# A change to a kernel

A Trainium2 kernel in raw Bass. Each change is traced through the code before it is run; then its result is given, and at the end why.

## The inputs

The reference program's inputs, by name, type and shape:

~~~text
x: float32 [6250, 64]
src: int32 [206250]
dst: int32 [206250]
edge_attr_64: float32 [206250, 64]
L0_gnn_u: float32 [16, 32]
L0_gnn_W1: float32 [128, 128]
L0_gnn_b1: float32 [128]
L0_gnn_W2: float32 [128, 128]
L0_gnn_b2: float32 [128]
L0_gnn_Wa: float32 [128, 224]
L0_gnn_ba: float32 [128]
L0_gnn_Wb: float32 [64, 128]
L0_gnn_bb: float32 [64]
~~~

## The kernel

This version passes the check below. Parts that the changes do not touch are left out, as marked.

~~~python
import concourse.bass as bass
from concourse import mybir
from contextlib import ExitStack
N, E, D, H, DU = 6250, 206250, 64, 128, 32
P = 128
TILE = 128
TPG = 4
GE = TILE * TPG
RING = 8
NG = -(-E // GE)
NT = NG * TPG
PAIRS = -(-NG // 2)
WIN = 64
GPP = 4
RB = -(-N // (P * 2)) * 2
NROWS = P * RB
RU = -(-N // P)
# ... lines 18 to 24 stand in the diff
NACC = 3
ZLEAD = 4
# ... lines 27 to 33 stand in the diff
def chunk_rows(c0, c1):
    return RCH * c0, min(RCH * c1, RB)
def kept_rows(c0, c1):
    return RCH * c0, min(RCH * c1, RU)
LAST_SORTED = 386
NBIN = RU
LO = P
BA = 7
CAP = 4
OVER = 60
PLACES = NBIN * CAP
HEAD = P - OVER
PW = 2 * P
# ... lines 47 to 57 stand in the diff
UNIT_RING, SPARE = 3, 3
TAIL_LAG, TAIL_LEAD = 5, 1
# ... lines 60 to 64 left out
BINNED = [g for g in range(NG) if is_sorted(g)]
PLAIN_NO = {g: n for n, g in enumerate(PLAIN)}
BINNED_NO = {g: n for n, g in enumerate(BINNED)}
NH = len(BINNED)
NV = NH // 2
BLOCKS = [BINNED[k:k + BLOCK] for k in range(0, NH, BLOCK)]
# ... lines 71 to 83 left out
    table, used, n = {}, [0] * NSETS, 0
# ... lines 85 to 96 left out
def unit_steps():
    at = {}
# ... lines 99 to 105 left out
    for q in range(UNITS):
        s = firsts[-1] + (q if q < alone else alone + (q - alone) // 2)
        at.setdefault(s, []).append((len(BLOCKS) - 1, q))
# ... lines 109 to 116 stand in the diff
LOADS_AT = {}
for at, units in sorted(UNITS_AT.items()):
    for k, q in units:
# ... lines 120 to 129 left out
    return sum(len(u) for at, u in UNITS_AT.items() if at <= s)
def arrived(m):
    parts = {n: unit_bins(q)[1] for (_, q), n in UNIT_NO.items()}
    return sum(parts[n] for n in users(m))
# ... lines 134 to 140 stand in the diff
    ACT = mybir.ActivationFunctionType
    AX = mybir.AxisListType
    ds = bass.ds
    table = nc.dram_tensor("p_table", (NROWS, H), f32, kind="Internal").ap()
    sums = [nc.dram_tensor(f"sums{k}", (NROWS, C), f32, kind="Internal").ap() for k in range(NSETS)]
    rows_src = nc.dram_tensor("rows_src", (P * GPP, GE), u16, kind="Internal").ap()
    rows_dst = nc.dram_tensor("rows_dst", (P, GPP * GE), u8, kind="Internal").ap()
    slots = nc.dram_tensor("slots", (NH, PLACES, TPG * W), f32, kind="Internal").ap()
    ctx = ExitStack()
    with ctx:
        def sb(name, shape, dt):
            return ctx.enter_context(nc.sbuf_tensor(name, shape, dt))
        def sem(name):
            return ctx.enter_context(nc.semaphore(name))
        x_sb = sb("x_sb", [P, RB, D], f32)
        h_sb = sb("h_sb", [P, RB, D], f32)
# ... lines 157 to 162 left out
        RW = GPP * GE
# ... lines 164 to 167 left out
        SQ = RB * D
        regA = sb("regA", [P, max(2 * RW + SQ, o3)], f32)
        src_ri = regA[:, 0:RW].bitcast(i32).rearrange("p (b e) -> p b e", e=GE)
        dst_ri = regA[:, RW:2 * RW].bitcast(i32).rearrange("p (b e) -> p b e", e=GE)
        sq = regA[:, 2 * RW:2 * RW + SQ].rearrange("p (r f) -> p r f", f=D)
# ... lines 173 to 175 left out
        X = regA[:, o2:o3].rearrange("p (s t f) -> p s t f", s=GRING, f=H)
        SA = regA[:, 0:NACC * NSETS * KC].rearrange("p (s k c) -> p s k c", s=NACC, k=NSETS)
        regB = sb("regB", [P, max(RB * H, NBIN * C)], f32)
        p_sb = regB[:, 0:RB * H].rearrange("p (r f) -> p r f", f=H)
# ... lines 180 to 182 left out
        def parts():
            at = [0]
            def take(width):
                at[0] += width
                assert at[0] <= WC
# ... lines 188 to 198 stand in the diff
        slot_sb = take(4 * TPG * W).rearrange("p (s h t c) -> p s h t c", s=2, h=2, t=TPG)
        BR = take(UNIT_RING * PAIR * TPG * W).rearrange("p (s b t c) -> p s b t c", s=UNIT_RING, b=PAIR, t=TPG)
        oh2 = take(2 * PAIR * TPG * LO).rearrange("p (s b t c) -> p s b t c", s=2, b=PAIR, t=TPG)
        take = parts()
# ... lines 203 to 208 left out
        take = parts()
# ... lines 210 to 213 left out
        zT = take(2 * GE).rearrange("p (s e) -> p s e", s=2)
        binF = sb("binF", [P, NS], f32)
# ... lines 216 to 222 stand in the diff
        toscrap = sb("toscrap", [P, NT], f32)
        base = sb("base", [1, P * GPP], i32)
        L = sb("L", [P, RING, H], f32)
        h1 = sb("h1", [P, 2, GE], f32)
# ... lines 227 to 234 left out
        over = sb("over", [P, 2, 2 * TPG - 1], bf16)
# ... lines 236 to 238 left out
        V = sb("V", [P, 2, W], f32)
# ... lines 240 to 246 left out
        prefix = sb("prefix", [P, P], bf16)
        bins = sb("bins", [P, NBIN], f32)
# ... lines 249 to 259 stand in the diff
        onesf = sb("onesf", [P, P], f32)
        onesb = sb("onesb", [P, P], bf16)
        winrow = sb("winrow", [P, 1], f32)
        oh_row = sb("oh_row", [P, 1], f32)
        scrapc = sb("scrapc", [P, 1], f32)
        epsc = sb("epsc", [P, 1], f32)
        midc = sb("midc", [P, 4], f32)
        w1x = sb("w1x", [P, 2, H], f32)
        w2 = sb("w2", [H, H], f32)
        wax = sb("wax", [P, 2, H], f32)
        waa = sb("waa", [H, H], f32)
# ... lines 271 to 277 stand in the diff
        bbb = sb("bbb", [P, D], f32)
        stat = sb("stat", [P, 5, RB], f32)
        viol = sb("viol", [P, 6], f32)
        mode = sb("mode", [1, 1], i32)
        rc = sb("rc", [P, 2, RCH], f32)
        bank = ctx.enter_context(nc.psum_tensor("bank", [P, 8, 512], f32))
# ... lines 284 to 289 left out
        def psL1(s):
            return bank[:, 2 + s, :]
        def psL2(s):
            return bank[:, 4 + s, :]
        psSum = bank[:, 6:8, 0:2 * W]
        def psSlot(t):
# ... lines 296 to 302 stand in the diff
        dst_cols_in = sem("dst_cols_in")
        base_in = sem("base_in")
        w1_in = sem("w1_in")
# ... lines 306 to 311 stand in the diff
        dve_step = sem("dve_step")
        act_step = sem("act_step")
        ln_centred = sem("ln_centred")
        ln_squared = sem("ln_squared")
        ln_var = sem("ln_var")
        ln_std = sem("ln_std")
        h_ready = sem("h_ready")
        hT_psum = sem("hT_psum")
        hT_ready = sem("hT_ready")
        p_psum = sem("p_psum")
        p_ready = sem("p_ready")
        table_stored = sem("table_stored")
        far_ready = sem("far_ready")
        viol_sum = sem("viol_sum")
        mode_ready = sem("mode_ready")
        src16_ready = sem("src16_ready")
        rows_stored = sem("rows_stored")
        dstR_ready = sem("dstR_ready")
        dst8_ready = sem("dst8_ready")
        srcF_ready = sem("srcF_ready")
        toscrap_ready = sem("toscrap_ready")
        seedable = sem("seedable")
        seeded = sem("seeded")
        xbb_ready = sem("xbb_ready")
        zb_psum = sem("zb_psum")
        biasz_ready = sem("biasz_ready")
        ea_in = [sem(f"ea_in{q}") for q in range(4)]
        win_in = [sem(f"win_in{q}") for q in range(RING)]
# ... lines 340 to 345 left out
        l1_done = sem("l1_done")
        h1_ready = sem("h1_ready")
# ... lines 348 to 377 left out
        unit_done = sem("unit_done")
# ... lines 379 to 391 stand in the diff
        gS_ready = sem("gS_ready")
# ... lines 393 to 403 left out
        def wait(eng, s, value):
            if value > 0:
                eng.wait_ge(s, value)
# ... lines 407 to 414 left out
                eng.wait_ge(slot_done, TPG * (BINNED_NO[g] + 1))
# ... lines 416 to 476 stand in the diff
                            sp.wait_ge(mask_ready, PLAIN_NO[ROW_PAIRS[m - 2][-1]] + 1)
                        r = src_row(s) // 2 * 2
                        sp.dma_start(sB[:, m % 2, :, :].rearrange("p i e -> p (i e)"), rows_src[r:r + 2, :].rearrange("(a i) e -> a (i e)", a=1).broadcast_to([P, 2 * GE])).then_inc(sB_in[m % 2], 16)
# ... lines 480 to 514 left out
            for c in range(NCH + OLAG):
# ... lines 516 to 520 left out
                if c >= OLAG:
                    n = c - OLAG
                    sp.wait_ge(o_ready, n + 1)
                    r0, r1 = kept_rows(n, n + 1)
                    sp.dma_start(out_v[:, r0:r1, :], o_sb[:, r0:r1, :]).then_inc(stored, 16)
# ... lines 526 to 543 stand in the diff
            nc.gpsimd.iota(lows[:, :, :], [[1, PAIR], [NBIN, LO]], base=0, channel_multiplier=0, allow_small_or_imprecise_dtypes=True).then_inc(consts, 1)
            nc.gpsimd.iota(weight[:, :].bitcast(i32), [[0, 1]], base=TOP, channel_multiplier=-(1 << 23)).then_inc(consts, 1)
            pool.wait_ge(consts, CONSTS)
            nc.gpsimd.tensor_scalar(weight25[:, :], weight[:, :], 2.5, None, ALU.mult).then_inc(consts, 1)
            nc.gpsimd.tensor_copy(h2[:, :, :, C], weight[:, :].unsqueeze(2).broadcast_to([P, 2, TPG])).then_inc(consts, 1)
            nc.gpsimd.affine_select(out=ident[:, :], in_=ident[:, :], compare_op=ALU.not_equal, fill=1.0, base=0,
                                    pattern=[[-1, P]], channel_multiplier=1).then_inc(consts, 1)
            nc.gpsimd.affine_select(out=tri[:, :], in_=tri[:, :], compare_op=ALU.is_ge, fill=0.0, base=0,
# ... lines 552 to 595 stand in the diff
            pool.reg_load(nought, zeros[0:1, 0:1].bitcast(i32))
            pool.reg_add(bound, nought, NROWS - 1)
            last_row = pool.alloc_register("last_row")
            pool.reg_add(last_row, nought, NROWS - 1)
            def gather(n):
                s = n % GRING
                wait(pool, gathered[s], 16 * TPG * (n // GRING))
# ... lines 603 to 682 left out
            with pool.If(general == 1):
                pool.wait_ge(rows_stored, 32)
                for s in range(-GLEAD, NG + VLAG):
# ... lines 686 to 733 stand in the diff
                if t == 0:
                    wait(act, slot_out[n % 2], 32 * (n // 2))
                    wait(act, vpre_ready, n - 1)
                nc.scalar.activation(slot_sb[:, n % 2, :, t, :], psSlot(t), ACT.Copy).then_inc(slot_ready, 1)
            def seed(g):
# ... lines 739 to 745 stand in the diff
            for s in range(STEPS):
# ... lines 747 to 753 stand in the diff
                    act.wait_ge(sum_done, n + 1)
# ... lines 755 to 757 left out
                    nc.scalar.activation(scat[:, n % 4, :, :].rearrange("p (a t) c -> p a (t c)", a=2), psSum, ACT.Copy).then_inc(scat_ready, 1)
# ... lines 759 to 797 left out
        def _(dve):
            VE = nc.vector
            count = [0]
            def link(ins):
                count[0] += 1
                ins.then_inc(dve_step, 1)
                dve.wait_ge(dve_step, count[0])
            half = (WIN - 1) / 2
            VE.memset(zeros[:, :], 0.0).then_inc(zeroed, 1)
# ... lines 807 to 867 stand in the diff
                row = over[:, k, 0:TPG].copy()
                return bass.AP(row.tensor, row.offset, [list(row.ap[0]), [1, TPG], [1, TPG - 1]])
# ... lines 870 to 879 left out
            for s in range(-3, STEPS + 1):
# ... lines 881 to 951 left out
                for k, q in UNITS_AT.get(s + 1, ()):
# ... lines 953 to 955 left out
                    wait(dve, unit_done, m - 1)
                    for i in range(nb):
                        made = VE.scalar_tensor_tensor(out=oh2[0:rows, m % 2, i, :, :], in0=loaded(m)[0:rows, i, :, C:W].broadcast_to([rows, TPG, LO]), scalar=-float(b),
# ... lines 959 to 965 stand in the diff
                if c < NCH:
# ... lines 967 to 980 left out
                if c >= 3:
# ... lines 982 to 984 left out
                    VE.tensor_tensor(o_sb[:, r0:r1, :], bank[:, 4 + n % 2, 0:(r1 - r0) * D].rearrange("p (r f) -> p r f", f=D),
                                    x_sb[:, r0:r1, :], ALU.add).then_inc(o_ready, 1)
        @block.tensor
# ... lines 988 to 997 stand in the diff
                        pe.wait_ge(hT_ready, c - 1)
                    r0, r1 = chunk_rows(c, c + 1)
                    for q in range((r1 - r0) // 2):
                        r = r0 + 2 * q
                        last = T.transpose(bank[:, c % 2, q * P:(q + 1) * P], h_sb[:, r:r + 2, :].rearrange("p r f -> p (r f)"), ident[:, :])
                    last.then_inc(hT_psum, 1)
                if c >= 1:
                    n = c - 1
                    pe.wait_ge(hT_ready, n + 1)
                    if n >= 2:
                        pe.wait_ge(p_ready, n - 1)
                    r0, r1 = chunk_rows(n, n + 1)
# ... lines 1010 to 1040 stand in the diff
                elif is_sorted(g):
                    pe.wait_ge(slot_ready, TPG * (BINNED_NO[g] + 1))
            def free_row(s):
                wait(pe, vmask_ready, sum(1 for g in BINNED if closes(g) and g <= s - VBC - 1))
# ... lines 1045 to 1224 left out
~~~

## The check

Each version is built for the chip and then run in the instruction-level simulator with its race detector on. The run must end, and the outputs must be finite and agree with the reference within bounds. A version can fail by a data race, a semaphore race, a deadlock, NaN or inf, wrong values, a read of memory that it has not written, or a refusal by the build. The simulator fills memory that was never written with NaN and refuses most reads of bytes that still belong to an earlier tile. The race detector takes semaphore waits and drains, with what follows from them, as order. Queue order serves between TensorE's matmuls and transposes, except in the row-tile case below; on another engine it does not order a compute instruction's write after an earlier compute instruction's read, whatever the distance. It also counts as data races, when nothing orders them, two engines on one PSUM bank and 32-partition quadrant, reads included; two matmuls from different row tiles of one tiling mode into one bank and quadrant; and two Pool instructions in which different Q7 cores both read or both write the same 16 partitions, the cores being counted from each operand's start partition. A wait on an engine's compute instruction covers its earlier compute instructions. Most reads of SBUF or PSUM bytes last written under another tensor's name are refused, padding included.

## Change 1, to the kernel above

~~~diff
--- before.py
+++ after.py
@@ -18,7 +18,7 @@
 NKEPT = P * RU
 RCH = 4
 NCH = -(-RB // RCH)
-HALVES = [(0, 7), (7, NCH)]
+PIECES = [(0, 4), (4, 8), (8, NCH)]
 C = H + 1
 SCRAP = N
 GRING, GLEAD = 4, 3
@@ -27,7 +27,7 @@
 OLAG = 8
 NSETS = 4
 ZQ = 5
-ZFIRST, ZMID = 9, 2
+ZEARLY, ZFIRST, ZMID = 4, 9, 2
 ZAFTER = (0, 1, 1, 1, 1, 1, 2, 2)
 EPS = 1e-5
 assert ZFIRST + ZMID + sum(ZAFTER) == ZQ * NSETS and NG <= P * GPP and N + P < NROWS and N + WIN <= NROWS
@@ -47,11 +47,17 @@
 W = C + 1
 BLOCK = 32
 QLAG, VPRE, VREAD, VBC, VMASK, VSUM, VLAG = 6, 3, 7, 6, 7, 8, 5
-ODD = 208
+ODD = 196
 NS = ODD * TPG
-NTP = 2 * NS
 PACK = 16
 NPACK = NS // PACK
+WIDE = PACK * BA
+ROUNDS = [[(0, 4), (4, 5)]] + [[(a, a + 4), (a + 4, a + 8)] for a in range(5, 45, 8)] + [[(45, 49)]]
+PARTS = [part for parts in ROUNDS for part in parts]
+EARLY = 3
+DIGITS_AT = (0, PACK * ROUNDS[EARLY][0][0], NS)
+OVER_ROWS = len(PARTS) * (PACK // TPG)
+HOT_DVE = 4
 MAGIC = 12582912.0
 PAIR = 2
 UNITS = -(-NBIN // PAIR)
@@ -109,8 +115,9 @@
     return at
 UNITS_AT = unit_steps()
 STEPS = max(max(UNITS_AT) + TAIL_LEAD + 1, NG + VSUM + 1)
-CONSTS = 17
-DERIVED = 10
+CONSTS = 16
+DERIVED = 6
+MASKED = 7
 TOP = 190 << 23
 XBB_STEP = 200
 UNIT_NO = {kq: n for n, kq in enumerate(kq for s in sorted(UNITS_AT) for kq in UNITS_AT[s])}
@@ -134,7 +141,7 @@
 def unit_bins(q):
     return PAIR * q, min(PAIR, NBIN - PAIR * q)
 assert LO * NBIN == NKEPT >= N and OVER + PLACES == PW and 2 * OVER <= P and NH == 2 * NV and NG + max(VSUM, VLAG) < STEPS and LAST_SORTED <= 2 * ODD
-assert NBIN == BA * BA and PACK * BA <= P and NS % (4 * PACK) == 0 and all(len(units) == 1 for units in UNITS_AT.values() if units[0][0] < len(BLOCKS) - 1)
+assert NBIN == BA * BA and PACK * BA <= P and NS == NPACK * PACK and PARTS[-1][1] == NPACK and 2 * NS <= NT and all(len(units) == 1 for units in UNITS_AT.values() if units[0][0] < len(BLOCKS) - 1)
 def build(nc, x, src_cols, dst_cols, src_rows, dst_rows, ea, u, w1t, b1, w2t, b2, wat, ba, wbt, bb, out):
     f32, bf16, i32, u16, u8 = mybir.dt.float32, mybir.dt.bfloat16, mybir.dt.int32, mybir.dt.uint16, mybir.dt.uint8
     ALU = mybir.AluOpType
@@ -188,11 +195,11 @@
                 return regC[:, at[0] - width:at[0]]
             return take
         take = parts()
-        srcI = take(NTP).bitcast(i32)
+        srcI = take(NT).bitcast(i32)
         quot = take(NS)
-        A1 = take(NS * BA // 2).bitcast(bf16).rearrange("p (a c) -> p a c", c=BA)
-        A2 = take(NS * BA // 2).bitcast(bf16).rearrange("p (a c) -> p a c", c=BA)
-        spill = take(4 * PACK * BA).bitcast(bf16).rearrange("p (s a c) -> p s a c", s=2, a=4)
+        A1 = take(NS * BA // 2).bitcast(bf16).rearrange("p (n c a) -> p n c a", c=BA, a=PACK)
+        A2 = take(NS * BA // 2).bitcast(bf16).rearrange("p (n c a) -> p n c a", c=BA, a=PACK)
+        spill = take(8 * WIDE).bitcast(bf16).rearrange("p (s j c) -> p s j c", s=2, j=2)
         take = parts()
         S = take(4 * GE).rearrange("p (s t e) -> p s t e", s=4, t=TPG)
         perm = take(2 * TPG * PW).rearrange("p (s t c) -> p s t c", s=2, t=TPG)
@@ -216,7 +223,7 @@
         unitF = sb("unitF", [P, NS], f32)
         src16 = sb("src16", [P, GPP, GE], u16)
         dstR = sb("dstR", [P, GPP, GE], bf16)
-        srcF = sb("srcF", [P, NTP], f32)
+        srcF = sb("srcF", [P, NT], f32)
         dst8 = sb("dst8", [P, GPP, GE], u8)
         dB = dstR[:, :, :].rearrange("p b e -> p (b e)").bitcast(u8).rearrange("p (s b e) -> p s b e", s=2, b=GPP)
         sB = src16[:, :, :].rearrange("p (s i) e -> p s i e", s=2)
@@ -249,11 +256,11 @@
         ranks = sb("ranks", [P, CAP], f32)
         overs = sb("overs", [P, OVER], f32)
         lows = sb("lows", [P, PAIR, LO], f32)
-        same = sb("same", [PACK * BA, PACK, BA], f32)
-        group4 = sb("group4", [PACK * BA, PACK // TPG], bf16)
-        full = sb("full", [PACK // TPG, 1], f32)
-        over4 = sb("over4", [PACK // TPG, NPACK], f32)
-        spilt = sb("spilt", [PACK * BA, NPACK], bf16)
+        same = sb("same", [WIDE, 4, BA, PACK], f32)
+        gpad = sb("gpad", [WIDE, 2 * OVER_ROWS - PACK // TPG], bf16)
+        group4 = gpad[:, OVER_ROWS - PACK // TPG:OVER_ROWS]
+        full = sb("full", [OVER_ROWS, 1], f32)
+        over4 = sb("over4", [OVER_ROWS, 2, 4], f32)
         zeros = sb("zeros", [P, NROWS // P // ZQ * C], f32)
         ident = sb("ident", [P, P], f32)
         tri = sb("tri", [P, P], f32)
@@ -271,7 +278,8 @@
         wau = sb("wau", [DU, H], f32)
         wb = sb("wb", [H, D], f32)
         u0 = sb("u0", [DU, 1], f32)
-        b1b = sb("b1b", [P, H], f32)
+        b1c = sb("b1c", [H, 1], f32)
+        warm = sb("warm", [P, 1], f32)
         b2b = sb("b2b", [P, H], f32)
         bac = sb("bac", [H, 1], f32)
         biasz = sb("biasz", [H, 1], f32)
@@ -296,7 +304,7 @@
             return bank[:, 6 + t % 2, 0:2 * W].rearrange("p (h c) -> p h c", h=2)
         def psZ(c):
             return bank[:, (2, 3, 6, 7)[c % 4], :]
-        x_in = [sem(f"x_in{n}") for n in range(2)]
+        x_in = [sem(f"x_in{n}") for n in range(len(PIECES))]
         src_rows_in = sem("src_rows_in")
         dst_rows_in = sem("dst_rows_in")
         src_cols_in = sem("src_cols_in")
@@ -306,6 +314,8 @@
         w2_in = sem("w2_in")
         b2_in = sem("b2_in")
         wz_in = sem("wz_in")
+        u_in = sem("u_in")
+        w_zeroed = sem("w_zeroed")
         consts = sem("consts")
         zeroed = sem("zeroed")
         set_zeroed = [sem(f"set_zeroed{k}") for k in range(NSETS)]
@@ -379,13 +389,14 @@
         acc_ready = sem("acc_ready")
         ends_zeroed = sem("ends_zeroed")
         digits_ready = sem("digits_ready")
-        A12_ready = sem("A12_ready")
+        hot_ready = [sem(f"hot_ready{n}") for n in range(2)]
+        unitF_ready = sem("unitF_ready")
+        group4_ready = sem("group4_ready")
         bin_step = sem("bin_step")
         binF_ready = sem("binF_ready")
         spill_psum = sem("spill_psum")
         spill_ready = sem("spill_ready")
-        spilt_ready = sem("spilt_ready")
-        tiles_psum = sem("tiles_psum")
+        spill_used = sem("spill_used")
         full_ready = sem("full_ready")
         gB_in = sem("gB_in")
         gstep = sem("gstep")
@@ -416,61 +427,66 @@
         @block.sync
         def _(sp):
             x_v = x[0:NKEPT, :].rearrange("(p r) f -> p r f", p=P)
-            for n, (c0, c1) in enumerate(HALVES):
+            table_v = table[0:NKEPT, :].rearrange("(p r) f -> p r f", p=P)
+            def zero(k):
+                q = k % ZQ
+                sp.dma_start(sums[k // ZQ][q * NROWS // ZQ:(q + 1) * NROWS // ZQ, :].rearrange("(p b) c -> p (b c)", p=P), zeros[:, :]).then_inc(set_zeroed[k // ZQ], 16)
+            def store_p(n):
+                c0, c1 = PIECES[n]
+                r0, r1 = kept_rows(c0, c1)
+                sp.wait_ge(p_ready, c1)
+                sp.dma_start(table_v[:, r0:r1, :], p_sb[:, r0:r1, :]).then_inc(table_stored, 16)
+            for n, (c0, c1) in enumerate(PIECES):
                 r0, r1 = kept_rows(c0, c1)
                 sp.dma_start(x_sb[:, r0:r1, :], x_v[:, r0:r1, :]).then_inc(x_in[n], 16)
             sp.dma_start(dst_ri, dst_rows).then_inc(dst_rows_in, 16)
             sp.dma_start(src_ri, src_rows).then_inc(src_rows_in, 16)
-            sp.wait_ge(consts, CONSTS + DERIVED)
-            for q in range(2):
-                sp.dma_start(w1x[q * D:(q + 1) * D, q, :], w1t[0:D, :]).then_inc(w1_in, 16)
-            sp.dma_start(b1b[:, :], b1.partition_broadcast(P)).then_inc(w1_in, 16)
+            sp.wait_ge(zeroed, 1)
+            sp.dma_start(table[NKEPT:NROWS, :], zeros[:, 0:H]).then_inc(ends_zeroed, 16)
+            sp.dma_start(out[NKEPT:NROWS, :], zeros[:, 0:D]).then_inc(ends_zeroed, 16)
+            for k in range(ZEARLY):
+                zero(k)
             sp.dma_start(L[0:D, :, :], w1t[D:2 * D, :].unsqueeze(1).broadcast_to([D, RING, H])).then_inc(w2_in, 16)
             sp.dma_start(w2[:, :], w2t).then_inc(w2_in, 16)
             with nc.allow_non_contiguous_dma("first dst of each group"):
                 sp.dma_start(base[0:1, :], dst_rows[:, :, 0:1].rearrange("(a s) b o -> a (s b o)", a=1)).then_inc(base_in, 16)
-            def zero(k):
-                q = k % ZQ
-                sp.dma_start(sums[k // ZQ][q * NROWS // ZQ:(q + 1) * NROWS // ZQ, :].rearrange("(p b) c -> p (b c)", p=P), zeros[:, :]).then_inc(set_zeroed[k // ZQ], 16)
-            def store_p(n):
-                c0, c1 = HALVES[n]
-                r0, r1 = kept_rows(c0, c1)
-                sp.wait_ge(p_ready, c1)
-                sp.dma_start(table_v[:, r0:r1, :], p_sb[:, r0:r1, :]).then_inc(table_stored, 16)
-            table_v = table[0:NKEPT, :].rearrange("(p r) f -> p r f", p=P)
-            sp.wait_ge(zeroed, 1)
-            sp.dma_start(table[NKEPT:NROWS, :], zeros[:, 0:H]).then_inc(ends_zeroed, 16)
-            sp.dma_start(out[NKEPT:NROWS, :], zeros[:, 0:D]).then_inc(ends_zeroed, 16)
-            for k in range(ZFIRST):
+            sp.wait_ge(w_zeroed, 2)
+            for q in range(2):
+                sp.dma_start(wax[q * D:(q + 1) * D, q, :], wat[0:D, :]).then_inc(wz_in, 16)
+            sp.dma_start(waa[:, :], wat[D:D + H, :]).then_inc(wz_in, 16)
+            sp.dma_start(wb[:, :], wbt).then_inc(wz_in, 16)
+            sp.dma_start(bbb[:, :], bb.partition_broadcast(P)).then_inc(wz_in, 16)
+            for k in range(ZEARLY, ZFIRST):
                 zero(k)
             store_p(0)
+            sp.wait_ge(dst8_ready, 1)
+            sp.dma_start(rows_dst, dst8[:, :, :].rearrange("p b e -> p (b e)")).then_inc(rows_stored, 16)
             store_p(1)
+            sp.wait_ge(src16_ready, 1)
+            sp.dma_start(rows_src.rearrange("(p b) e -> p b e", b=GPP), src16[:, :, :]).then_inc(rows_stored, 16)
             for k in range(ZMID):
                 zero(ZFIRST + k)
-            sp.wait_ge(src16_ready, 1)
-            sp.dma_start(rows_src.rearrange("(p b) e -> p b e", b=GPP), src16[:, :, :]).then_inc(rows_stored, 16)
-            sp.wait_ge(dst8_ready, 1)
-            sp.dma_start(rows_dst, dst8[:, :, :].rearrange("p b e -> p (b e)")).then_inc(rows_stored, 16)
+            store_p(2)
             sp.wait_ge(base_in, 16)
             sp.wait_ge(w2_in, 32)
-            sp.wait_ge(far_ready, 1)
             for s in range(STEPS):
                 if s < NG:
                     if s % 2 == 0:
                         wait(sp, l1_done, s - RING + 2)
                         sp.dma_start(R[0:D, s % RING:s % RING + 2, :], ea[s // 2].rearrange("f (q e) -> f q e", q=2)).then_inc(ea_in[(s // 2) % 4], 16)
-                    wait(sp, l1_done, s - RING + 1)
                     if s == 0:
-                        sp.wait_ge(table_stored, 32)
-                        sp.wait_ge(ends_zeroed, 32)
-                    row = sp.value_load(base[0:1, s:s + 1], min_val=0, max_val=N - 1)
-                    sp.dma_start(L[D:P, s % RING, :], table[ds(row, WIN), :]).then_inc(win_in[s % RING], 16)
-                    if s == 0:
+                        sp.wait_ge(act_step, 1)
                         sp.wait_ge(rows_stored, 32)
                     if s % GPP == 0:
                         i = s // GPP
                         wait(sp, oh_ready, GPP * (i - 1))
                         sp.dma_start(dB[D:P, i % 2, :, :].rearrange("p b e -> p (b e)"), rows_dst[i].partition_broadcast(P - D)).then_inc(dB_in[i % 2], 16)
+                    wait(sp, l1_done, s - RING + 1)
+                    if s == 0:
+                        sp.wait_ge(table_stored, 16 * len(PIECES))
+                        sp.wait_ge(ends_zeroed, 32)
+                    row = sp.value_load(base[0:1, s:s + 1], min_val=0, max_val=N - 1)
+                    sp.dma_start(L[D:P, s % RING, :], table[ds(row, WIN), :]).then_inc(win_in[s % RING], 16)
                     if s in ROW_PAIR_AT:
                         m = ROW_PAIR_AT[s]
                         if m >= 2:
@@ -526,18 +542,19 @@
             sp.wait_ge(stored, 16 * NCH)
         @block.gpsimd
         def _(pool):
+            nc.gpsimd.memset(w1x[:, :, :], 0.0).then_inc(w_zeroed, 1)
+            nc.gpsimd.memset(wax[:, :, :], 0.0).then_inc(w_zeroed, 1)
             nc.gpsimd.memset(ident[:, :], 0.0).then_inc(consts, 1)
             nc.gpsimd.memset(tri[:, :], 1.0).then_inc(consts, 1)
             nc.gpsimd.memset(onesf[:, :], 1.0).then_inc(consts, 1)
             nc.gpsimd.memset(onesb[:, :], 1.0).then_inc(consts, 1)
             nc.gpsimd.memset(h2[:, :, :, H:W], 1.0).then_inc(consts, 1)
-            nc.gpsimd.memset(w1x[:, :, :], 0.0).then_inc(consts, 1)
-            nc.gpsimd.memset(wax[:, :, :], 0.0).then_inc(consts, 1)
             nc.gpsimd.iota(winrow[:, :], [[0, 1]], base=-D, channel_multiplier=1, allow_small_or_imprecise_dtypes=True).then_inc(consts, 1)
             nc.gpsimd.iota(scrapc[:, :], [[0, 1]], base=SCRAP, channel_multiplier=1, allow_small_or_imprecise_dtypes=True).then_inc(consts, 1)
             nc.gpsimd.memset(prefix[:, :], 1.0).then_inc(consts, 1)
-            nc.gpsimd.memset(same[:, :, :], 1.0).then_inc(consts, 1)
-            nc.gpsimd.memset(group4[:, :], 1.0).then_inc(consts, 1)
+            nc.gpsimd.memset(same[:, :, :, :], 0.0).then_inc(consts, 1)
+            nc.gpsimd.memset(gpad[:, 0:OVER_ROWS - PACK // TPG], 0.0).then_inc(consts, 1)
+            nc.gpsimd.memset(gpad[:, OVER_ROWS:], 0.0).then_inc(consts, 1)
             nc.gpsimd.iota(bins[:, :], [[1, NBIN]], base=0, channel_multiplier=0, allow_small_or_imprecise_dtypes=True).then_inc(consts, 1)
             nc.gpsimd.iota(ranks[:, :], [[1, CAP]], base=64, channel_multiplier=0, allow_small_or_imprecise_dtypes=True).then_inc(consts, 1)
             nc.gpsimd.iota(overs[:, :], [[1, OVER]], base=64, channel_multiplier=0, allow_small_or_imprecise_dtypes=True).then_inc(consts, 1)
@@ -552,44 +569,44 @@
                                     pattern=[[-1, P]], channel_multiplier=1).then_inc(consts, 1)
             nc.gpsimd.affine_select(out=prefix[:, :], in_=prefix[:, :], compare_op=ALU.is_ge, fill=0.0, base=0,
                                     pattern=[[1, P]], channel_multiplier=-1).then_inc(consts, 1)
-            nc.gpsimd.affine_select(out=same[:, :, :], in_=same[:, :, :], compare_op=ALU.is_ge, fill=0.0, base=0,
-                                    pattern=[[-BA, PACK], [0, BA]], channel_multiplier=1).then_inc(consts, 1)
-            nc.gpsimd.affine_select(out=group4[:, :], in_=group4[:, :], compare_op=ALU.is_ge, fill=0.0, base=0,
-                                    pattern=[[-TPG * BA, PACK // TPG]], channel_multiplier=1).then_inc(consts, 1)
-            pool.wait_ge(consts, CONSTS + 7)
+            pool.wait_ge(consts, CONSTS + 5)
             nc.gpsimd.affine_select(out=prefix[:, :], in_=prefix[:, :], compare_op=ALU.not_equal, fill=64.0, base=0,
                                     pattern=[[1, P]], channel_multiplier=-1).then_inc(consts, 1)
-            nc.gpsimd.affine_select(out=same[:, :, :], in_=same[:, :, :], compare_op=ALU.is_ge, fill=0.0, base=BA - 1,
-                                    pattern=[[BA, PACK], [0, BA]], channel_multiplier=-1).then_inc(consts, 1)
-            nc.gpsimd.affine_select(out=group4[:, :], in_=group4[:, :], compare_op=ALU.is_ge, fill=0.0, base=TPG * BA - 1,
-                                    pattern=[[TPG * BA, PACK // TPG]], channel_multiplier=-1).then_inc(consts, 1)
-            pool.wait_ge(consts, CONSTS + DERIVED)
+            for c in range(BA):
+                if c:
+                    pool.wait_ge(consts, CONSTS + 6 + c)
+                nc.gpsimd.affine_select(out=same[:, :, :, :], in_=same[:, :, :, :], compare_op=ALU.not_equal, fill=1.0, base=-PACK * c,
+                                        pattern=[[0, 4], [0, BA], [-1, PACK]], channel_multiplier=1).then_inc(consts, 1)
+            pool.wait_ge(consts, CONSTS + DERIVED + MASKED)
             G = nc.gpsimd
             bstep = [0]
             def whole(ins):
                 bstep[0] += 1
                 ins.then_inc(bin_step, 1)
                 pool.wait_ge(bin_step, bstep[0])
-            def floored(to, of, by):
-                whole(G.tensor_scalar(to, of, 1.0 / by, -(by - 1) / (2.0 * by), ALU.mult, ALU.add))
-                whole(G.tensor_scalar(to, to, MAGIC, None, ALU.add))
-                whole(G.tensor_scalar(to, to, MAGIC, None, ALU.subtract))
             pool.wait_ge(src_cols_in, 16)
-            G.iota(srcF[:, NT:NTP], [[0, NTP - NT]], base=0, channel_multiplier=1, allow_small_or_imprecise_dtypes=True).then_inc(srcF_ready, 1)
-            G.tensor_copy(srcF[:, 0:NT], srcI[:, 0:NT]).then_inc(srcF_ready, 1)
-            pool.wait_ge(srcF_ready, 2)
+            G.tensor_copy(srcF[:, :], srcI).then_inc(srcF_ready, 1)
+            pool.wait_ge(srcF_ready, 1)
             odd = srcF[:, 0:2 * NS].rearrange("p (i h t) -> p i h t", h=2, t=TPG)[:, :, 1, :]
             quots = quot.rearrange("p (i t) -> p i t", t=TPG)
-            floored(quots, odd, NBIN)
-            whole(G.tensor_scalar(quots, quots, -float(NBIN), None, ALU.mult))
+            whole(G.tensor_scalar(quots, odd, 1.0 / NBIN, -(NBIN - 1) / (2.0 * NBIN), ALU.mult, ALU.add))
+            whole(G.tensor_scalar(quot, quot, MAGIC, 1.0, ALU.add, ALU.mult))
+            whole(G.tensor_scalar(quot, quot, MAGIC, -float(NBIN), ALU.subtract, ALU.mult))
             G.tensor_tensor(binF[:, :].rearrange("p (i t) -> p i t", t=TPG), quots, odd, ALU.add).then_inc(binF_ready, 1)
             pool.wait_ge(binF_ready, 1)
-            floored(quot, binF[:, :], BA)
-            G.tensor_scalar(unitF[:, :], quot, -float(BA), None, ALU.mult).then_inc(digits_ready, 1)
-            pool.wait_ge(digits_ready, 1)
-            G.tensor_tensor(unitF[:, :], unitF[:, :], binF[:, :], ALU.add).then_inc(digits_ready, 1)
+            whole(G.tensor_scalar(quot, binF[:, :], 1.0 / BA, -(BA - 1) / (2.0 * BA), ALU.mult, ALU.add))
+            whole(G.tensor_scalar(quot, quot, MAGIC, 1.0, ALU.add, ALU.mult))
+            G.tensor_scalar(quot, quot, MAGIC, 1.0, ALU.subtract, ALU.mult).then_inc(digits_ready, 1)
+            pool.wait_ge(src_rows_in, 16)
+            G.tensor_copy(src16[:, :, :].rearrange("p (q i) e -> p i q e", q=2), src_ri.rearrange("p (i q) e -> p i q e", q=2)).then_inc(src16_ready, 1)
+            pool.wait_ge(unitF_ready, 1)
+            for n in range(2):
+                a0, a1 = DIGITS_AT[n], DIGITS_AT[n + 1]
+                for c in range(HOT_DVE, BA):
+                    G.tensor_scalar(A1[:, a0 // PACK:a1 // PACK, c, :], unitF[:, a0:a1].rearrange("p (n a) -> p n a", a=PACK), float(c), 1.0, ALU.is_equal, ALU.mult).then_inc(hot_ready[n], 1)
+            G.tensor_scalar(toscrap[:, :], srcF[:, :], -1.0, scrapc[:, :], ALU.mult, ALU.add).then_inc(toscrap_ready, 1)
             pool.wait_ge(mode_ready, 1)
-            pool.wait_ge(table_stored, 32)
+            pool.wait_ge(table_stored, 16 * len(PIECES))
             nought = pool.alloc_register("nought")
             bound = pool.alloc_register("bound")
             pool.wait_ge(zeroed, 1)
@@ -686,48 +703,59 @@
                     step(s, True)
         @block.scalar
         def _(act):
+            act.dma_start(srcI, src_cols).then_inc(src_cols_in, 16)
+            act.wait_ge(w_zeroed, 1)
+            for q in range(2):
+                act.dma_start(w1x[q * D:(q + 1) * D, q, :], w1t[0:D, :]).then_inc(w1_in, 16)
+            act.wait_ge(zeroed, 2)
+            nc.scalar.activation(warm[:, :], epsc[:, :], ACT.Sqrt)
             act.dma_start(b2b[:, :], b2.partition_broadcast(P)).then_inc(b2_in, 16)
-            act.dma_start(srcI[:, 0:NT], src_cols).then_inc(src_cols_in, 16)
-            act.wait_ge(consts, CONSTS + DERIVED)
-            for q in range(2):
-                act.dma_start(wax[q * D:(q + 1) * D, q, :], wat[0:D, :]).then_inc(wz_in, 16)
-            act.dma_start(waa[:, :], wat[D:D + H, :]).then_inc(wz_in, 16)
-            act.dma_start(wau[:, :], wat[D + H:D + H + DU, :]).then_inc(wz_in, 16)
-            act.dma_start(wb[:, :], wbt).then_inc(wz_in, 16)
-            with nc.allow_non_contiguous_dma("two columns of a float per partition"):
-                act.dma_start(u0[:, :], u[0:1, :].rearrange("a k -> k a")).then_inc(wz_in, 16)
-                act.dma_start(bac[:, :], ba.rearrange("(k a) -> k a", a=1)).then_inc(wz_in, 16)
-            act.dma_start(bbb[:, :], bb.partition_broadcast(P)).then_inc(wz_in, 16)
-            act.wait_ge(ln_centred, 1)
-            (a0, a1), (a2, a3) = [chunk_rows(c0, c1) for c0, c1 in HALVES]
-            nc.scalar.activation(sq[:, a0:a1, :], h_sb[:, a0:a1, :], ACT.Square).then_inc(ln_squared, 1)
-            act.wait_ge(ln_centred, 2)
-            nc.scalar.activation(sq[:, a2:a3, :], h_sb[:, a2:a3, :], ACT.Square).then_inc(ln_squared, 1)
-            act.wait_ge(ln_var, 1)
-            nc.scalar.activation(stat[:, 2, a0:a1], stat[:, 1, a0:a1], ACT.Sqrt, bias=epsc[:, :], scale=1.0 / D).then_inc(ln_std, 1)
-            act.wait_ge(ln_var, 2)
-            nc.scalar.activation(stat[:, 2, a2:a3], stat[:, 1, a2:a3], ACT.Sqrt, bias=epsc[:, :], scale=1.0 / D).then_inc(ln_std, 1)
-            act.wait_ge(src_rows_in, 16)
-            nc.scalar.activation(src16[:, :, :].rearrange("p (q i) e -> p i q e", q=2), src_ri.rearrange("p (i q) e -> p i q e", q=2), ACT.Copy).then_inc(src16_ready, 1)
-            for c in range(NCH):
-                act.wait_ge(hT_psum, c + 1)
+            with nc.allow_non_contiguous_dma("columns of a float per partition"):
+                act.dma_start(b1c[:, :], b1.rearrange("(k a) -> k a", a=1)).then_inc(b2_in, 16)
+                act.dma_start(u0[:, :], u[0:1, :].rearrange("a k -> k a")).then_inc(u_in, 16)
+                act.dma_start(bac[:, :], ba.rearrange("(k a) -> k a", a=1)).then_inc(u_in, 16)
+            act.dma_start(wau[:, :], wat[D + H:D + H + DU, :]).then_inc(u_in, 16)
+            def square(n):
+                r0, r1 = chunk_rows(*PIECES[n])
+                act.wait_ge(ln_centred, n + 1)
+                nc.scalar.activation(sq[:, r0:r1, :], h_sb[:, r0:r1, :], ACT.Square).then_inc(ln_squared, 1)
+            def root(n):
+                r0, r1 = chunk_rows(*PIECES[n])
+                act.wait_ge(ln_var, n + 1)
+                nc.scalar.activation(stat[:, 2, r0:r1], stat[:, 1, r0:r1], ACT.Sqrt, bias=epsc[:, :], scale=1.0 / D).then_inc(ln_std, 1)
+            def evac_hT(c):
                 r0, r1 = chunk_rows(c, c + 1)
                 q = (r1 - r0) // 2
+                act.wait_ge(hT_psum, c + 1)
                 nc.scalar.activation(hT[:, c, 0:q, :], bank[:, c % 2, 0:q * P].rearrange("p (q e) -> p q e", e=P), ACT.Copy).then_inc(hT_ready, 1)
-            act.wait_ge(dstR_ready, 1)
+            def evac_p(c):
+                r0, r1 = chunk_rows(c, c + 1)
+                act.wait_ge(p_psum, c + 1)
+                nc.scalar.activation(p_sb[:, r0:r1, :], bank[:, 2 + c % 2, 0:(r1 - r0) * H].rearrange("p (r f) -> p r f", f=H), ACT.Copy).then_inc(p_ready, 1)
+            square(0)
+            root(0)
+            square(1)
+            evac_hT(0)
+            for c in range(1, NCH + 1):
+                if c < NCH:
+                    evac_hT(c)
+                evac_p(c - 1)
+                if c == 1:
+                    root(1)
+                if c == 2:
+                    square(2)
+                if c == 3:
+                    root(2)
+                if c == 5:
+                    act.wait_ge(dstR_ready, 1)
+                    nc.scalar.activation(dst8[:, :, :], dstR[:, :, :], ACT.Copy).then_inc(dst8_ready, 1)
             act.wait_ge(zeroed, 4)
             nc.scalar.activation(far, dstR[:, :, :].rearrange("p b e -> p (b e)"), ACT.Abs, bias=midc[:, 0:1]).then_inc(act_step, 1)
             act.wait_ge(act_step, 1)
             nc.scalar.activation(far, far, ACT.Relu, bias=midc[:, 1:2], accum_out=viol[:, 1:2]).then_inc(far_ready, 1)
-            nc.scalar.activation(dst8[:, :, :], dstR[:, :, :], ACT.Copy).then_inc(dst8_ready, 1)
-            act.wait_ge(tiles_psum, 1)
-            nc.scalar.activation(over4[:, :], bank[0:PACK // TPG, 2, 0:NPACK], ACT.Relu, bias=midc[0:PACK // TPG, 2:3], accum_out=full[:, 0:1]).then_inc(full_ready, 1)
             act.wait_ge(far_ready, 1)
-            act.wait_ge(srcF_ready, 2)
-            act.wait_ge(consts, CONSTS + DERIVED)
-            nc.scalar.activation(toscrap[:, :], srcF[:, 0:NT], ACT.Identity, bias=scrapc[:, :], scale=-1.0).then_inc(toscrap_ready, 1)
             act.wait_ge(zb_psum, 1)
-            nc.scalar.activation(biasz[:, :], bank[:, 6, 0:1], ACT.Identity, bias=bac[:, :]).then_inc(biasz_ready, 1)
+            nc.scalar.activation(biasz[:, :], bank[:, 3, 0:1], ACT.Identity, bias=bac[:, :]).then_inc(biasz_ready, 1)
             def evac_slots(g, t):
                 n = BINNED_NO[g]
                 act.wait_ge(slot_done, TPG * n + t + 1)
@@ -739,7 +767,7 @@
                 if g >= 2:
                     act.wait_ge(h2_ready, g - 1)
                 nc.scalar.activation(psL2(g % 2).rearrange("p (t f) -> p t f", t=TPG), b2b[:, :].unsqueeze(1).broadcast_to([P, TPG, H]), ACT.Copy).then_inc(seeded, 1)
-            act.wait_ge(b2_in, 16)
+            act.wait_ge(b2_in, 32)
             act.wait_ge(seedable, 1)
             for g in range(2):
                 seed(g)
@@ -747,7 +775,7 @@
                 if s < NG:
                     act.wait_ge(l1_done, s + 1)
                     wait(act, l2_done, s - 1)
-                    nc.scalar.activation(h1[:, s % 2, :], psL1(s % 2), ACT.Relu).then_inc(h1_ready, 1)
+                    nc.scalar.activation(h1[:, s % 2, :], psL1(s % 2), ACT.Relu, bias=b1c[:, :]).then_inc(h1_ready, 1)
                 g = s - 2
                 if is_plain(g):
                     n = PLAIN_NO[g]
@@ -807,61 +835,94 @@
             VE.memset(epsc[:, :], EPS).then_inc(zeroed, 1)
             VE.memset(midc[:, 0:1], -half)
             VE.memset(midc[:, 1:2], -half - 0.5).then_inc(zeroed, 1)
-            VE.memset(midc[:, 2:3], -float(TPG * PLACES + OVER))
             VE.memset(x_sb[:, RU:RB, :], 0.0)
             VE.memset(viol[:, :], 0.0).then_inc(zeroed, 1)
-            for n, (c0, c1) in enumerate(HALVES):
-                r0, r1 = chunk_rows(c0, c1)
+            VE.memset(over[:, :, :], 0.0)
+            link(VE.memset(V[:, :, :], 0.0))
+            def marked(ins):
+                count[0] += 1
+                ins.then_inc(dve_step, 1)
+                return count[0]
+            def mean(n):
+                r0, r1 = chunk_rows(*PIECES[n])
                 dve.wait_ge(x_in[n], 16)
                 dve.wait_ge(zeroed, 4)
                 link(VE.tensor_reduce(stat[:, 0, r0:r1], x_sb[:, r0:r1, :], axis=AX.X, op=ALU.add))
-                link(VE.tensor_scalar(stat[:, 3, r0:r1], stat[:, 0, r0:r1], 1.0 / D, None, ALU.mult))
+                return marked(VE.tensor_scalar(stat[:, 3, r0:r1], stat[:, 0, r0:r1], 1.0 / D, None, ALU.mult))
+            def centre(n, mean_at):
+                r0, r1 = chunk_rows(*PIECES[n])
+                dve.wait_ge(dve_step, mean_at)
                 VE.tensor_tensor(h_sb[:, r0:r1, :], x_sb[:, r0:r1, :], stat[:, 3, r0:r1].unsqueeze(2).broadcast_to([P, r1 - r0, D]), ALU.subtract).then_inc(ln_centred, 1)
-            for n, (c0, c1) in enumerate(HALVES):
-                r0, r1 = chunk_rows(c0, c1)
+            def spread(n):
+                r0, r1 = chunk_rows(*PIECES[n])
                 dve.wait_ge(ln_squared, n + 1)
                 VE.tensor_reduce(stat[:, 1, r0:r1], sq[:, r0:r1, :], axis=AX.X, op=ALU.add).then_inc(ln_var, 1)
-            for n, (c0, c1) in enumerate(HALVES):
-                r0, r1 = chunk_rows(c0, c1)
+            def scale(n):
+                r0, r1 = chunk_rows(*PIECES[n])
                 dve.wait_ge(ln_std, n + 1)
                 link(VE.reciprocal(stat[:, 4, r0:r1], stat[:, 2, r0:r1]))
                 VE.scalar_tensor_tensor(out=h_sb[:, r0:r1, :], in0=h_sb[:, r0:r1, :], scalar=0.0, in1=stat[:, 4, r0:r1].unsqueeze(2).broadcast_to([P, r1 - r0, D]),
                                        op0=ALU.max, op1=ALU.mult).then_inc(h_ready, 1)
+            centre(0, mean(0))
+            mean1 = mean(1)
+            spread(0)
+            centre(1, mean1)
+            scale(0)
+            mean2 = mean(2)
+            spread(1)
+            centre(2, mean2)
+            scale(1)
+            spread(2)
             dve.wait_ge(dst_rows_in, 16)
             VE.tensor_tensor(dstR[:, :, :], dst_ri, dst_ri[:, :, 0:1].broadcast_to([P, GPP, GE]), ALU.subtract).then_inc(dstR_ready, 1)
-            dve.wait_ge(w1_in, 48)
-            for c in range(NCH):
-                dve.wait_ge(p_psum, c + 1)
-                r0, r1 = chunk_rows(c, c + 1)
-                VE.tensor_tensor(p_sb[:, r0:r1, :], bank[:, 2 + c % 2, 0:(r1 - r0) * H].rearrange("p (r f) -> p r f", f=H),
-                                b1b[:, :].unsqueeze(1).broadcast_to([P, r1 - r0, H]), ALU.add).then_inc(p_ready, 1)
-                if c >= NCH - BA:
-                    dve.wait_ge(digits_ready, 1)
-                    VE.tensor_scalar(A2[:, :, c - NCH + BA], quot, float(c - NCH + BA), None, ALU.is_equal).then_inc(A12_ready, 1)
+            scale(2)
+            def one_hot(digit, of, c, n):
+                a0, a1 = DIGITS_AT[n], DIGITS_AT[n + 1]
+                VE.tensor_scalar(digit[:, a0 // PACK:a1 // PACK, c, :], of[:, a0:a1].rearrange("p (n a) -> p n a", a=PACK), float(c), None, ALU.is_equal).then_inc(hot_ready[n], 1)
+            def spill_over(k):
+                dve.wait_ge(spill_psum, k + 1)
+                wait(dve, spill_used, k - 1)
+                b = (0, 6)[k % 2]
+                own = same[:, :, :, :].rearrange("p q c a -> p (q c a)")
+                if all(a1 - a0 == 4 for a0, a1 in ROUNDS[k]):
+                    w = len(ROUNDS[k])
+                    made = VE.scalar_tensor_tensor(out=spill[0:WIDE, k % 2, 0:w, :], in0=bank[0:WIDE, b:b + w, 0:4 * WIDE], scalar=float(CAP),
+                                                   in1=own.unsqueeze(1).broadcast_to([WIDE, w, 4 * WIDE]), op0=ALU.max, op1=ALU.mult)
+                else:
+                    for j, (a0, a1) in enumerate(ROUNDS[k]):
+                        w = (a1 - a0) * WIDE
+                        made = VE.scalar_tensor_tensor(out=spill[0:WIDE, k % 2, j, 0:w], in0=bank[0:WIDE, b + j, 0:w], scalar=float(CAP),
+                                                       in1=own[:, 0:w], op0=ALU.max, op1=ALU.mult)
+                made.then_inc(spill_ready, 1)
             dve.wait_ge(consts, CONSTS + DERIVED)
-            dve.wait_ge(digits_ready, 2)
+            dve.wait_ge(digits_ready, 1)
+            dve.wait_ge(binF_ready, 1)
+            VE.scalar_tensor_tensor(out=unitF[:, :], in0=quot, scalar=-float(BA), in1=binF[:, :], op0=ALU.mult, op1=ALU.add).then_inc(unitF_ready, 1)
             for c in range(BA):
-                VE.tensor_scalar(A1[:, :, c], unitF[:, :], float(c), None, ALU.is_equal).then_inc(A12_ready, 1)
-            wide = PACK * BA
-            for k in range(NPACK // 4):
-                dve.wait_ge(spill_psum, k + 1)
-                wait(dve, spilt_ready, k - 1)
-                VE.scalar_tensor_tensor(out=spill[0:wide, k % 2, :, :], in0=bank[0:wide, 4 + k % 2, 0:4 * wide].rearrange("p (a c) -> p a c", c=wide), scalar=float(CAP),
-                                       in1=same[:, :, :].rearrange("p a c -> p (a c)").unsqueeze(1).broadcast_to([wide, 4, wide]), op0=ALU.max, op1=ALU.mult).then_inc(spill_ready, 1)
-                dve.wait_ge(spill_ready, k + 1)
-                with nc.allow_low_precision("whole numbers up to 156"):
-                    VE.tensor_reduce(spilt[:, 4 * k:4 * k + 4], spill[0:wide, k % 2, :, :], axis=AX.X, op=ALU.add).then_inc(spilt_ready, 1)
+                one_hot(A2, quot, c, 0)
+            dve.wait_ge(unitF_ready, 1)
+            for c in range(HOT_DVE):
+                one_hot(A1, unitF, c, 0)
+            dve.wait_ge(consts, CONSTS + DERIVED + MASKED)
+            with nc.allow_low_precision("zeros and ones"):
+                VE.tensor_reduce(group4, same[:, 0, 0, :].rearrange("p (g t) -> p g t", t=TPG), axis=AX.X, op=ALU.add).then_inc(group4_ready, 1)
+            for c in range(BA):
+                one_hot(A2, quot, c, 1)
+            spill_over(0)
+            for c in range(HOT_DVE):
+                one_hot(A1, unitF, c, 1)
+            for k in range(1, len(ROUNDS)):
+                spill_over(k)
+            dve.wait_ge(spill_used, len(ROUNDS))
+            link(VE.tensor_reduce(over4[:, 0, :], bank[0:OVER_ROWS, 2, 0:4 * WIDE].rearrange("p (a c) -> p a c", c=WIDE), axis=AX.X, op=ALU.add))
+            VE.scalar_tensor_tensor(out=over4[:, 1, :], in0=over4[:, 0, :], scalar=TPG * PLACES + OVER + 0.5, in1=over4[:, 0, :],
+                                    op0=ALU.is_gt, op1=ALU.mult, accum_out=full[:, 0:1]).then_inc(full_ready, 1)
             dve.wait_ge(viol_sum, 1)
-            link(VE.tensor_scalar(viol[:, 2:3], bank[:, 7, 0:1], 0.0, None, ALU.is_gt))
+            link(VE.tensor_scalar(viol[:, 2:3], bank[:, 2, 0:1], 0.0, None, ALU.is_gt))
             VE.tensor_copy(mode[0:1, 0:1], viol[0:1, 2:3]).then_inc(mode_ready, 1)
             link(VE.scalar_tensor_tensor(out=oh_row[:, :], in0=viol[:, 2:3], scalar=-1e6, in1=winrow[:, :], op0=ALU.mult, op1=ALU.add))
-            dve.wait_ge(srcF_ready, 2)
+            dve.wait_ge(srcF_ready, 1)
             dve.wait_ge(toscrap_ready, 1)
-            dve.wait_ge(binF_ready, 1)
-            dve.wait_ge(spilt_ready, NPACK // 4)
-            dve.wait_ge(tiles_psum, 1)
-            link(VE.memset(over[:, :, :], 0.0))
-            link(VE.memset(V[:, :, :], 0.0))
             def sB_of(g):
                 return sB[:, ROW_PAIR_OF[g] % 2, src_row(g) % 2, :]
             def flags_before(k):
@@ -959,7 +1020,7 @@
                                                        in1=lows[0:rows, i, :].unsqueeze(1).broadcast_to([rows, TPG, LO]), op0=ALU.add, op1=ALU.is_equal)
                     made.then_inc(oh2_ready, 1)
                 if s == XBB_STEP:
-                    dve.wait_ge(wz_in, 16 * 8)
+                    dve.wait_ge(wz_in, 16 * 5)
                     VE.tensor_tensor(x_sb[:, :, :], x_sb[:, :, :], bbb[:, :].unsqueeze(1).broadcast_to([P, RB, D]), ALU.add).then_inc(xbb_ready, 1)
             dve.wait_ge(xbb_ready, 1)
             for c in range(NCH + 3):
@@ -988,10 +1049,14 @@
         def _(pe):
             T = nc.tensor
             pe.wait_ge(consts, CONSTS + DERIVED)
-            pe.wait_ge(w1_in, 48)
+            pe.wait_ge(zeroed, 4)
+            for k in range(2):
+                last = T.matmul(psL2(k), ident[:, :], zeros[:, 0:GE], start=True, stop=True)
+            last.then_inc(seedable, 1)
+            pe.wait_ge(w1_in, 32)
             for c in range(NCH + 1):
                 if c < NCH:
-                    for n, (c0, _) in enumerate(HALVES):
+                    for n, (c0, _) in enumerate(PIECES):
                         if c == c0:
                             pe.wait_ge(h_ready, n + 1)
                     if c >= 2:
@@ -1010,31 +1075,43 @@
                     for q in range((r1 - r0) // 2):
                         last = T.matmul(bank[:, 2 + n % 2, 2 * q * H:2 * (q + 1) * H], hT[:, n, q, :], w1x[:, :, :].rearrange("p s f -> p (s f)"), start=True, stop=True)
                     last.then_inc(p_psum, 1)
-            pe.wait_ge(A12_ready, 2 * BA)
-            wide = PACK * BA
-            for k in range(NPACK // 4):
+            pe.wait_ge(p_ready, NCH)
+            pe.wait_ge(u_in, 48)
+            T.matmul(bank[:, 3, 0:1], wau[:, :], u0[:, :], start=True, stop=True).then_inc(zb_psum, 1)
+            def count_tiles(k):
+                if k == 0:
+                    pe.wait_ge(hot_ready[0], 2 * BA)
+                if k == EARLY:
+                    pe.wait_ge(hot_ready[1], 2 * BA)
                 wait(pe, spill_ready, k - 1)
-                for q in range(4):
-                    a = PACK * (4 * k + q)
-                    last = T.matmul(bank[0:wide, 4 + k % 2, q * wide:(q + 1) * wide], A2[:, a:a + PACK, :].rearrange("p a c -> p (a c)"),
-                                    A1[:, a:a + PACK, :].rearrange("p a c -> p (a c)"), start=True, stop=True)
+                for j, (a0, a1) in enumerate(ROUNDS[k]):
+                    for a in range(a0, a1):
+                        last = T.matmul(bank[0:WIDE, (0, 6)[k % 2] + j, (a - a0) * WIDE:(a - a0 + 1) * WIDE], A2[:, a, :, :].rearrange("p c a -> p (c a)"),
+                                        A1[:, a, :, :].rearrange("p c a -> p (c a)"), start=True, stop=True)
                 last.then_inc(spill_psum, 1)
-            pe.wait_ge(spilt_ready, NPACK // 4)
-            pe.wait_ge(zeroed, 4)
-            for k in range(2):
-                last = T.matmul(psL2(k), ident[:, :], zeros[:, 0:GE], start=True, stop=True)
-            last.then_inc(seedable, 1)
-            T.matmul(bank[0:PACK // TPG, 2, 0:NPACK], group4[:, :], spilt[:, :], start=True, stop=True).then_inc(tiles_psum, 1)
+            def add_totals(k):
+                if k == 0:
+                    pe.wait_ge(group4_ready, 1)
+                pe.wait_ge(spill_ready, k + 1)
+                for j, (a0, a1) in enumerate(ROUNDS[k]):
+                    at = PARTS.index((a0, a1))
+                    first = OVER_ROWS - (at + 1) * (PACK // TPG)
+                    last = T.matmul(bank[0:OVER_ROWS, 2, 0:(a1 - a0) * WIDE], gpad[:, first:first + OVER_ROWS], spill[0:WIDE, k % 2, j, 0:(a1 - a0) * WIDE],
+                                    start=at == 0, stop=at == len(PARTS) - 1)
+                last.then_inc(spill_used, 1)
+            for k in range(len(ROUNDS)):
+                count_tiles(k)
+                if k >= 1:
+                    add_totals(k - 1)
+            add_totals(len(ROUNDS) - 1)
+            pe.wait_ge(full_ready, 1)
             pe.wait_ge(far_ready, 1)
-            T.matmul(bank[:, 7, 0:1], onesf[:, :], viol[:, 1:2], start=True, stop=False)
-            pe.wait_ge(full_ready, 1)
-            T.matmul(bank[:, 7, 0:1], onesf[0:PACK // TPG, :], full[:, :], start=False, stop=True).then_inc(viol_sum, 1)
-            pe.wait_ge(wz_in, 16 * 8)
-            T.matmul(bank[:, 6, 0:1], wau[:, :], u0[:, :], start=True, stop=True).then_inc(zb_psum, 1)
+            T.matmul(bank[:, 2, 0:1], onesf[:, :], viol[:, 1:2], start=True, stop=False)
+            T.matmul(bank[:, 2, 0:1], onesf[0:OVER_ROWS, :], full[:, :], start=False, stop=True).then_inc(viol_sum, 1)
+            pe.wait_ge(wz_in, 16 * 5)
             pe.wait_ge(w2_in, 32)
             pe.wait_ge(mode_ready, 1)
             pe.wait_ge(biasz_ready, 1)
-            pe.wait_ge(p_ready, NCH)
             def free_sums(g):
                 if is_plain(g):
                     pe.wait_ge(scat_ready, PLAIN_NO[g] + 1)
~~~

### Trace

1. The diff, in order.
- Constants: three PIECES for two HALVES, ZEARLY, ODD 208→196, new ROUNDS, PARTS and OVER_ROWS, CONSTS 16, DERIVED 6, MASKED 7.
- Buffers: srcI and srcF become NT wide. A1 and A2 are laid out (n c a), spill is doubled, and same, gpad, over4, b1c and warm are new or reshaped.
- Semaphores: x_in×3, u_in, w_zeroed, hot_ready×2, unitF_ready, group4_ready, spill_used.
- sync: reordered loads and stores; far_ready becomes act_step.
- Pool: constants, digits, src16, part of A1, toscrap.
- ACT: evacuates p; dst8 comes earlier; b1 becomes the bias of h1.
- DVE: pipelined layer norm, one-hots, spill rounds, totals.
- PE: early zeroing of banks 4 and 5, zb in bank 3, counts in banks 0, 1, 6, 7, totals in bank 2.

2. Sizes. NG=403, NT=1612, NS=784, NPACK=49; 2·NS=1568≤1612 and 386≤392, so the asserts hold. ROUNDS has 7 entries: (0,4)(4,5), five pairs from 5 to 45, and (45,49). PARTS is 13 long and OVER_ROWS 52. DIGITS_AT=(0,336,784), and rounds 0..2 end at tile 21 = 336/16. The first regC part takes 1612+784+2·2744+896=8780 words. The second part's printed takes already sum to 2048+2048+2080+3120+2048=11344 under the same WC assert, so 8780 fits. Separate tensors grow by about 160 bytes net before padding.

3. consts. The memsets and iotas are ident, tri, onesf, onesb, h2, winrow, scrapc, prefix, same, two gpad, bins, ranks, overs, lows, weight: 16. Then weight25, h2, ident, tri and prefix make 5, and the second prefix makes 6. The `same` pass c waits CONSTS+6+c; for c=1 that is 23, reached after pass 0. The final 29 equals 16+6+7. Only Pool increments, and every operand starts at partition 0, so core ownership agrees.

4. Mask values. The expression p−16c−a is zero when a=p−16c, so over seven passes `same[p,q,c',a]`=1 exactly for a=p mod 16. The count output has partition c·16+a and column c'·16+a', so the mask keeps equal tiles. group4 sums four a's, giving (p mod 16)//4. gpad columns 0:48 and 52:100 are memset and 48:52 are DVE's. For at=0, first=48 and the rows are 0..3; for at=12, first=0 and the rows are 48..51. Counts up to 128 are exact in bf16, and the reduction into bf16 stands under allow_low_precision.

5. Could accumulation in bank 2 meet unset columns? at=0 is (0,4), 448 columns, start=True; part (4,5) adds to columns 0:112; the rest add 448. All 52 rows are named each time. Nothing else starts a group in bank 2 until viol, after full_ready. The threshold 844.5 matches 784+60. full is [52,1] against onesf[0:52]. Settled.

6. Count banks. Round 0 uses banks 0 and 1, round 1 banks 6 and 7, round 2 banks 0 and 1 again after `wait(pe, spill_ready, k - 1)`=1, so DVE's read of round 0 is over. Bank 0's earlier ACT reader evac_hT(12) is covered by hT_ready 13, and banks 2 and 3 by `pe.wait_ge(p_ready, NCH)`. spill slot k%2 is rewritten after spill_used k−1. The Trainium skill makes any two engines on one bank and quadrant a collision; here concurrent users sit in different banks. The viol matmuls in bank 2 follow full_ready, and l1 in banks 2 and 3 follows mode_ready and biasz_ready.

7. Can hot_ready deadlock? hot_ready[0] needs 7 A2 and 4 A1 from DVE, and 3 from Pool after unitF_ready: 14, the full total. spill_over(0) comes before DVE's second A1 half, but count_tiles(0) needs only hot_ready[0]. count_tiles(3) needs the second half, issued after spill_over(0). No cycle. The digit halves write disjoint c.

8. Layer norm against ACT. ACT runs square0, root0, square1, evac_hT(0). DVE runs centre0, mean1, spread0, centre1, scale0, mean2, spread1, centre2, scale1, spread2, dstR, scale2. root(1) at c=1 needs spread1, which needs square1: done. square(2) at c=2 needs centre2. root(2) at c=3 needs spread2, after scale1, after root(1). evac_hT(8) needs scale2, which needs root(2). dst8 at c=5 needs dstR, before scale2. PE at step c issues transpose c before p matmul c−1, matching ACT's evac_hT(c), evac_p(c−1). It ends at c=13 with no circular wait.

9. Moved loads. w1x: w_zeroed 1, two DMAs, 32. wax: w_zeroed 2, and five DMAs make 80. u0, bac and wau: 48. b2b and b1c: 32, awaited before the first h1. The warm activation reads epsc, written at zeroed 2. set_zeroed pieces 0..3, 4..8, 9..10 keep their order. table_stored reaches 48 and both printed waits follow.

10. b1 moves. Each edge previously received one table row carrying b1; now psL1 has features on partitions and b1c is [H,1], so the bias arrives once per edge.

11. Digits. (odd/49−48/98)+MAGIC is rounded by the fp32 store; subtracting MAGIC and multiplying by −49 is exact. quot is overwritten only after binF_ready. Each dependent Pool step waits, as the Trainium skill demands of Pool instructions across cores.

12. dstR is overwritten by dB. dst8 now runs before far. sync waits rows_stored 32 for dst8's store and `act_step` 1 for the Abs that reads dstR; the Relu touches only far. src16 is stored before sB loads. Closed by those waits.

13. Does the first `R[0:D, ...]` load, now before the act_step wait, meet far? far and R are defined in left-out lines. That far does not lie over src_ri is a guess, since its definition is left out. An overlap of far with R cannot be shown from the printed lines. src_ri and dst_ri themselves are covered by src16_ready and dst8_ready, both awaited earlier on sync.

14. over and V are zeroed early in tensors of their own, with a link after them. toscrap and binF keep orders through toscrap_ready and unitF.

15. Weighing: no printed line yields a certain fault. The riskiest new access is the dB load over dstR, closed by `sp.wait_ge(act_step, 1)` with rows_stored. The remaining risk is a race between far and R if they share bytes. A pass is expected.

Verdict before the run: it passes the check (chance of passing: 70 in 100).

### Result

The version passed the check.

## Why change 1 passed

A near version failed with a data race:

~~~text
RaceCondition: Single-core race (core 0)
WRITE(dstR) without proper synchronization with prior op READ(dstR) which is Activation instruction #43, but this WRITE is only synchronized with Activation instructions through #42. The current op is SDMA packets on HWDGE queue of SP (qSPDynamicHW) engines 0,1,2,3,4,5,6,7,8,9,10,11,12,13,14,15 (#32 on engine 0).
Prior Instruction I-27991 : ACT Activation wait:S[zeroed]>=4 out=[dt.bfloat16@regA_set+8192:[[16448, 128], [1, 2048]]] in=[dt.bfloat16@dstR_set:[[2048, 128], [1, 2048]], dt.float32@midc_set:[[4, 128], [1, 1]], 1, 0] func=ActivationFunctionType.Abs  update:S[act_step]++1
[cut]
~~~

From that version to this one:

~~~diff
--- before.py
+++ after.py
@@ -476,4 +476,5 @@
                         sp.dma_start(R[0:D, s % RING:s % RING + 2, :], ea[s // 2].rearrange("f (q e) -> f q e", q=2)).then_inc(ea_in[(s // 2) % 4], 16)
                     if s == 0:
+                        sp.wait_ge(act_step, 1)
                         sp.wait_ge(rows_stored, 32)
                     if s % GPP == 0:
~~~

The place most easily broken is the first `dB[D:P, i % 2, :, :]` load, because `dB` is a view of `dstR`. ACT's last printed reader of `dstR` is now the Abs into `far`, issued after dst8. Before the change, `sp.wait_ge(far_ready, 1)` stood ahead of sync's loop. dst8 also came after both far activations, so `rows_stored` at 32 implied the read was over. The change removes that wait and moves dst8 to c == 5. `sp.wait_ge(rows_stored, 32)` then says nothing about the Abs, and the latest ACT work that sync has waited for is `p_ready` 13, in `store_p(2)`.

The passing version adds `sp.wait_ge(act_step, 1)`, which the Abs itself increments. The near version differs by that one line. Its message names the pair: a write of `dstR` from the SP queue against the Abs, Activation instruction #43, with ACT synchronised only through #42. Eight printed ACT DMAs plus 34 activations up to `evac_p(12)` make 42, so #42 is likely that evacuation.

The deciding rule is the check's, borne out by the message: a wait on an engine's compute instruction covers that instruction and its earlier compute instructions, not the next. A chip run without the line was not run.

The trace in hindsight. The forecast was right. Steps 12 and 15 decided it: `dB` over `dstR`, with dst8 now ahead of far, closed by `act_step`. The near version's race is on exactly that pair.

Step 12 has one false phrase: "the Relu touches only far". It also reads `midc[:, 1:2]` and writes `accum_out=viol[:, 1:2]`. It does not touch `dstR`, so the conclusion stands. Step 7's last sentence is also wrong as worded: the two `DIGITS_AT` halves write the same c in disjoint packs, and it is DVE and Pool that split c in A1 at `HOT_DVE`; the writes are disjoint either way.

Step 13 guessed at left-out definitions of `far` and R. The message places `far` in regA, and the pass shows no reported race between `far` and the earlier R load. Step 10's account of table rows per edge and of psL1's layout also rests on left-out lines; the pass settles the values within the check's bounds. The recounts hold: 8780, 11344, 160 bytes, 29, 14, 844.5.

To carry over. When a change removes a wait and reorders the readers of a buffer that a DMA will overwrite, find the last reader in the new order and check that a remaining wait covers that instruction, not merely an earlier one on the same engine.
